# Reordered start-up of the message-filter stage: Vector set-up run through the skewed schedule, buffer clear on GpSimd, ordering through `listed`

A Trainium2 kernel in raw Bass, reviewed for correctness before it was run.

## The reference

~~~python
import numpy as np
import jax
import jax.numpy as jnp
def _softmax(x, axis=-1):
    return jax.nn.softmax(x, axis=axis)
def _gelu(x):
    return jax.nn.gelu(x, approximate=True)
def _silu(x):
    return jax.nn.silu(x)
def _sigmoid(x):
    return jax.nn.sigmoid(x)
def _layernorm(x, axis=-1, eps=1e-05):
    m = jnp.mean(x, axis=axis, keepdims=True)
    v = jnp.var(x, axis=axis, keepdims=True)
    return (x - m) / jnp.sqrt(v + eps)
def _scatter_add(tgt, idx, src, axis=0):
    return tgt.at[idx].add(src)
def _segment_sum(src, seg, n):
    return jax.ops.segment_sum(src, seg, n)
kernel_name = 'mk_gnn_preln_d4_gnn_r8_7b6047'
def setup_inputs(seed: int=0):
    np.random.seed(seed)
    _w = jnp.asarray
    def _rec_inputs():
        import jax
        import jax.numpy as jnp
        _gk = jax.random.key(seed)
        x = -0.000202 + 1 * jax.random.normal(jax.random.fold_in(_gk, 1), (6250, 128), jnp.float32)
        src = jax.random.randint(jax.random.fold_in(_gk, 2), (200000,), 0, 6250, jnp.int32)
        dst = jnp.minimum((6250 * jax.random.uniform(jax.random.fold_in(_gk, 3), (200000,)) ** 2.0).astype(jnp.int32), 49999)
        _o = jnp.argsort(dst, stable=True)
        src = src[_o]
        dst = dst[_o]
        edge_attr_20 = jax.random.uniform(jax.random.fold_in(_gk, 12), (200000, 20), jnp.float32, 0.0, 1)
        edge_type_64 = jax.random.randint(jax.random.fold_in(_gk, 14), (200000,), 0, 64, jnp.int32)
        edge_weight1 = jax.random.uniform(jax.random.fold_in(_gk, 15), (200000, 1), jnp.float32, 0.0, 1)
        return (x, src, dst, edge_attr_20, edge_type_64, edge_weight1)
    x, src, dst, edge_attr_20, edge_type_64, edge_weight1 = _rec_inputs()
    def _L0_gnn_setup():
        import jax, jax.numpy as jnp
        import numpy as np
        N_NODES = 6250
        N_EDGES = 75000
        D_IN = 128
        D_OUT = 128
        EPS = 0.0
        key = jax.random.key(seed)
        kx, ke, k1, k2, k3, k4 = jax.random.split(key, 6)
        x = jax.random.normal(kx, (N_NODES, D_IN), dtype=jnp.float32)
        edge_index = jax.random.randint(ke, (2, N_EDGES), 0, N_NODES, dtype=jnp.int64)
        s1 = 1.0 / np.sqrt(D_IN)
        s2 = 1.0 / np.sqrt(D_OUT)
        W1 = jax.random.uniform(k1, (D_IN, D_OUT), jnp.float32, -s1, s1)
        b1 = jax.random.uniform(k2, (D_OUT,), jnp.float32, -s1, s1)
        W2 = jax.random.uniform(k3, (D_OUT, D_OUT), jnp.float32, -s2, s2)
        b2 = jax.random.uniform(k4, (D_OUT,), jnp.float32, -s2, s2)
        return {'x': x, 'edge_index': edge_index, 'W1': W1, 'b1': b1, 'W2': W2, 'b2': b2}
    _L0_gnn_all = _L0_gnn_setup()
    _L0_gnn_in = {k: v for k, v in _L0_gnn_all.items() if k in ('W1', 'b1', 'W2', 'b2')}
    del _L0_gnn_all
    def _L1_gnn_setup():
        import jax, jax.numpy as jnp
        import numpy as np
        N_ATOMS = 6250
        N_PAIRS = 200000
        F = 128
        NF = 128
        RBF = 20
        LOG2 = float(np.log(2.0))
        def shifted_softplus(x):
            return jax.nn.softplus(x) - LOG2
        key = jax.random.key(seed)
        ks = jax.random.split(key, 12)
        inv = lambda n: 1.0 / np.sqrt(n)
        return {'atomic_embedding': jax.random.normal(ks[0], (N_ATOMS, F), jnp.float32), 'pair_indices': jax.random.randint(ks[1], (2, N_PAIRS), 0, N_ATOMS, jnp.int32), 'f_ij': jax.random.uniform(ks[2], (N_PAIRS, RBF), jnp.float32), 'f_ij_cutoff': jax.random.uniform(ks[3], (N_PAIRS, 1), jnp.float32), 'W_in': jax.random.normal(ks[4], (F, NF), jnp.float32) * inv(F), 'W_f1': jax.random.normal(ks[5], (RBF, NF), jnp.float32) * inv(RBF), 'b_f1': jnp.zeros((NF,), jnp.float32), 'W_f2': jax.random.normal(ks[6], (NF, NF), jnp.float32) * inv(NF), 'b_f2': jnp.zeros((NF,), jnp.float32), 'W_o1': jax.random.normal(ks[7], (NF, F), jnp.float32) * inv(NF), 'b_o1': jnp.zeros((F,), jnp.float32), 'W_o2': jax.random.normal(ks[8], (F, F), jnp.float32) * inv(F), 'b_o2': jnp.zeros((F,), jnp.float32)}
    _L1_gnn_all = _L1_gnn_setup()
    _L1_gnn_in = {k: v for k, v in _L1_gnn_all.items() if k in ('W_in', 'W_f1', 'b_f1', 'W_f2', 'b_f2', 'W_o1', 'b_o1', 'W_o2', 'b_o2')}
    del _L1_gnn_all
    def _L2_gnn_setup():
        import jax, jax.numpy as jnp
        import numpy as np
        N_NODES = 6250
        N_EDGES = 80000
        D = 128
        BN_EPS = 1e-05
        NEG_SLOPE = 0.2
        def _gatv2(x, edge_index, edge_attr, Wl, bl, Wr, br, We, att, bias_out):
            src, dst = (edge_index[0], edge_index[1])
            xl = x @ Wl + bl
            xr = x @ Wr + br
            e = edge_attr @ We
            m = xl[src] + xr[dst] + e
            m = jax.nn.leaky_relu(m, NEG_SLOPE)
            logits = m @ att
            n = x.shape[0]
            mx = jax.ops.segment_max(logits, dst, num_segments=n)
            ex = jnp.exp(logits - mx[dst])
            den = jax.ops.segment_sum(ex, dst, num_segments=n)
            alpha = ex / (den[dst] + 1e-16)
            out = jax.ops.segment_sum(xl[src] * alpha[:, None], dst, num_segments=n)
            return out + bias_out
        key = jax.random.key(seed)
        ks = jax.random.split(key, 8)
        s = 1.0 / np.sqrt(D)
        x = jax.random.normal(ks[0], (N_NODES, D), dtype=jnp.float32)
        edge_index = jax.random.randint(ks[1], (2, N_EDGES), 0, N_NODES, dtype=jnp.int32)
        edge_attr = jax.random.uniform(ks[2], (N_EDGES, 1), dtype=jnp.float32)
        Wl = jax.random.normal(ks[3], (D, D), dtype=jnp.float32) * s
        Wr = jax.random.normal(ks[4], (D, D), dtype=jnp.float32) * s
        We = jax.random.normal(ks[5], (1, D), dtype=jnp.float32) * s
        att = jax.random.normal(ks[6], (D,), dtype=jnp.float32) * s
        return {'x': x, 'edge_index': edge_index, 'edge_attr': edge_attr, 'Wl': Wl, 'bl': jnp.zeros((D,), jnp.float32), 'Wr': Wr, 'br': jnp.zeros((D,), jnp.float32), 'We': We, 'att': att, 'bias_out': jnp.zeros((D,), jnp.float32), 'bn_gamma': jnp.ones((D,), jnp.float32), 'bn_beta': jnp.zeros((D,), jnp.float32)}
    _L2_gnn_all = _L2_gnn_setup()
    _L2_gnn_in = {k: v for k, v in _L2_gnn_all.items() if k in ('Wl', 'bl', 'Wr', 'br', 'We', 'att', 'bias_out', 'bn_gamma', 'bn_beta')}
    del _L2_gnn_all
    def _L3_gnn_setup():
        import jax, jax.numpy as jnp
        import numpy as np
        from jax import lax
        EMBED_DIM = 128
        N_RELATIONS = 64
        N_ENTITIES = 12500
        N_EDGES = 75000
        key = jax.random.key(seed)
        k1, k2, k3, k4, k5, k6 = jax.random.split(key, 6)
        entity_emb = jax.random.normal(k1, (N_ENTITIES, EMBED_DIM), dtype=jnp.float32)
        heads = jax.random.randint(k2, (N_EDGES,), 0, N_ENTITIES)
        rels = jax.random.randint(k3, (N_EDGES,), 0, N_RELATIONS)
        tails = jax.random.randint(k4, (N_EDGES,), 0, N_ENTITIES)
        rel_embed_weight = 0.01 * jax.random.normal(k5, (N_RELATIONS, EMBED_DIM), dtype=jnp.float32)
        xavier = float(np.sqrt(6.0 / (EMBED_DIM + EMBED_DIM)))
        W = jax.random.uniform(k6, (EMBED_DIM, EMBED_DIM), dtype=jnp.float32, minval=-xavier, maxval=xavier)
        return {'entity_emb': entity_emb, 'rel_embed_weight': rel_embed_weight, 'W': W, 'heads': heads, 'rels': rels, 'tails': tails}
    _L3_gnn_all = _L3_gnn_setup()
    _L3_gnn_in = {k: v for k, v in _L3_gnn_all.items() if k in ('rel_embed_weight', 'W')}
    del _L3_gnn_all
    return {'x': x, 'src': src, 'dst': dst, 'edge_attr_20': edge_attr_20, 'edge_type_64': edge_type_64, 'edge_weight1': edge_weight1, 'L0_gnn_W1': _L0_gnn_in['W1'], 'L0_gnn_b1': _L0_gnn_in['b1'], 'L0_gnn_W2': _L0_gnn_in['W2'], 'L0_gnn_b2': _L0_gnn_in['b2'], 'L1_gnn_W_in': _L1_gnn_in['W_in'], 'L1_gnn_W_f1': _L1_gnn_in['W_f1'], 'L1_gnn_b_f1': _L1_gnn_in['b_f1'], 'L1_gnn_W_f2': _L1_gnn_in['W_f2'], 'L1_gnn_b_f2': _L1_gnn_in['b_f2'], 'L1_gnn_W_o1': _L1_gnn_in['W_o1'], 'L1_gnn_b_o1': _L1_gnn_in['b_o1'], 'L1_gnn_W_o2': _L1_gnn_in['W_o2'], 'L1_gnn_b_o2': _L1_gnn_in['b_o2'], 'L2_gnn_Wl': _L2_gnn_in['Wl'], 'L2_gnn_bl': _L2_gnn_in['bl'], 'L2_gnn_Wr': _L2_gnn_in['Wr'], 'L2_gnn_br': _L2_gnn_in['br'], 'L2_gnn_We': _L2_gnn_in['We'], 'L2_gnn_att': _L2_gnn_in['att'], 'L2_gnn_bias_out': _L2_gnn_in['bias_out'], 'L2_gnn_bn_gamma': _L2_gnn_in['bn_gamma'], 'L2_gnn_bn_beta': _L2_gnn_in['bn_beta'], 'L3_gnn_rel_embed_weight': _L3_gnn_in['rel_embed_weight'], 'L3_gnn_W': _L3_gnn_in['W']}
def reference(x, src, dst, edge_attr_20, edge_type_64, edge_weight1, L0_gnn_W1, L0_gnn_b1, L0_gnn_W2, L0_gnn_b2, L1_gnn_W_in, L1_gnn_W_f1, L1_gnn_b_f1, L1_gnn_W_f2, L1_gnn_b_f2, L1_gnn_W_o1, L1_gnn_b_o1, L1_gnn_W_o2, L1_gnn_b_o2, L2_gnn_Wl, L2_gnn_bl, L2_gnn_Wr, L2_gnn_br, L2_gnn_We, L2_gnn_att, L2_gnn_bias_out, L2_gnn_bn_gamma, L2_gnn_bn_beta, L3_gnn_rel_embed_weight, L3_gnn_W):
    import jax
    import jax.numpy as jnp
    def _L0_gnn_ref(x, edge_index, W1, b1, W2, b2):
        import jax, jax.numpy as jnp
        import numpy as np
        N_NODES = 6250
        N_EDGES = 75000
        D_IN = 128
        D_OUT = 128
        EPS = 0.0
        src = edge_index[0]
        dst = edge_index[1]
        agg = jax.ops.segment_sum(x[src], dst, num_segments=N_NODES)
        h = (1.0 + EPS) * x + agg
        h = jax.nn.relu(h @ W1 + b1)
        return h @ W2 + b2
    def _L1_gnn_ref(atomic_embedding, pair_indices, f_ij, f_ij_cutoff, W_in, W_f1, b_f1, W_f2, b_f2, W_o1, b_o1, W_o2, b_o2):
        import jax, jax.numpy as jnp
        import numpy as np
        N_ATOMS = 6250
        N_PAIRS = 200000
        F = 128
        NF = 128
        RBF = 20
        LOG2 = float(np.log(2.0))
        def shifted_softplus(x):
            return jax.nn.softplus(x) - LOG2
        idx_i = pair_indices[0]
        idx_j = pair_indices[1]
        x = atomic_embedding @ W_in
        W_ij = shifted_softplus(f_ij @ W_f1 + b_f1) @ W_f2 + b_f2
        W_ij = W_ij * f_ij_cutoff
        x_ij = x[idx_j] * W_ij
        out = jax.ops.segment_sum(x_ij, idx_i, num_segments=N_ATOMS)
        return shifted_softplus(out @ W_o1 + b_o1) @ W_o2 + b_o2
    def _L2_gnn_ref(x, edge_index, edge_attr, Wl, bl, Wr, br, We, att, bias_out, bn_gamma, bn_beta):
        import jax, jax.numpy as jnp
        import numpy as np
        N_NODES = 6250
        N_EDGES = 80000
        D = 128
        BN_EPS = 1e-05
        NEG_SLOPE = 0.2
        def _gatv2(x, edge_index, edge_attr, Wl, bl, Wr, br, We, att, bias_out):
            src, dst = (edge_index[0], edge_index[1])
            xl = x @ Wl + bl
            xr = x @ Wr + br
            e = edge_attr @ We
            m = xl[src] + xr[dst] + e
            m = jax.nn.leaky_relu(m, NEG_SLOPE)
            logits = m @ att
            n = x.shape[0]
            mx = jax.ops.segment_max(logits, dst, num_segments=n)
            ex = jnp.exp(logits - mx[dst])
            den = jax.ops.segment_sum(ex, dst, num_segments=n)
            alpha = ex / (den[dst] + 1e-16)
            out = jax.ops.segment_sum(xl[src] * alpha[:, None], dst, num_segments=n)
            return out + bias_out
        h = x + _gatv2(x, edge_index, edge_attr, Wl, bl, Wr, br, We, att, bias_out)
        h = jax.nn.gelu(h, approximate=False)
        mean = jnp.mean(h, axis=0)
        var = jnp.mean((h - mean) ** 2, axis=0)
        h = (h - mean) * jax.lax.rsqrt(var + BN_EPS) * bn_gamma + bn_beta
        return h
    def _L3_gnn_ref(entity_emb, rel_embed_weight, W, heads, rels, tails):
        import jax, jax.numpy as jnp
        import numpy as np
        from jax import lax
        EMBED_DIM = 128
        N_RELATIONS = 64
        N_ENTITIES = 12500
        N_EDGES = 75000
        n_entities = entity_emb.shape[0]
        e_h = entity_emb[heads]
        e_t = entity_emb[tails]
        e_r = rel_embed_weight[rels]
        score = jnp.sum(e_t * jnp.tanh(e_h + e_r), axis=-1)
        score_exp = jnp.exp(score - lax.stop_gradient(jnp.max(score)))
        score_sum = jax.ops.segment_sum(score_exp, heads, num_segments=n_entities)
        attn = score_exp / (score_sum[heads] + 1e-10)
        agg = jax.ops.segment_sum(attn[:, None] * e_t, heads, num_segments=n_entities)
        out = (entity_emb + agg) @ W.T
        return jax.nn.leaky_relu(out, negative_slope=0.2)
    edge_index = jnp.stack([src, dst])
    h = jnp.maximum(_layernorm(x, axis=-1), 0.0)
    x = x + _L0_gnn_ref(h, edge_index, L0_gnn_W1, L0_gnn_b1, L0_gnn_W2, L0_gnn_b2)
    h = jnp.maximum(_layernorm(x, axis=-1), 0.0)
    x = x + _L1_gnn_ref(h, edge_index, edge_attr_20, edge_weight1, L1_gnn_W_in, L1_gnn_W_f1, L1_gnn_b_f1, L1_gnn_W_f2, L1_gnn_b_f2, L1_gnn_W_o1, L1_gnn_b_o1, L1_gnn_W_o2, L1_gnn_b_o2)
    h = jnp.maximum(_layernorm(x, axis=-1), 0.0)
    x = x + _L2_gnn_ref(h, edge_index, edge_weight1, L2_gnn_Wl, L2_gnn_bl, L2_gnn_Wr, L2_gnn_br, L2_gnn_We, L2_gnn_att, L2_gnn_bias_out, L2_gnn_bn_gamma, L2_gnn_bn_beta)
    h = jnp.maximum(_layernorm(x, axis=-1), 0.0)
    x = x + _L3_gnn_ref(h, L3_gnn_rel_embed_weight, L3_gnn_W, src, edge_type_64, dst)
    return x
_drawn_inputs = setup_inputs
def setup_inputs(seed=0):
    import zlib
    import numpy as np
    out = dict(_drawn_inputs(seed))
    spreads = {'L1_gnn_b_f1': (0.0, 0.1),
     'L1_gnn_b_f2': (0.0, 0.1),
     'L1_gnn_b_o1': (0.0, 0.652),
     'L1_gnn_b_o2': (0.0, 0.441),
     'L2_gnn_bl': (0.0, 0.344),
     'L2_gnn_br': (0.0, 2.0),
     'L2_gnn_bias_out': (0.0, 0.323),
     'L2_gnn_bn_gamma': (1.0, 0.2),
     'L2_gnn_bn_beta': (0.0, 0.469)}
    factors = {'L0_gnn_b1': 8.0,
     'L0_gnn_b2': 4.681,
     'L2_gnn_Wr': 8.0,
     'L2_gnn_We': 29.925,
     'L2_gnn_att': 2.751,
     'L3_gnn_rel_embed_weight': 193.827}
    for name, (base, spread) in spreads.items():
        noise = np.random.default_rng([zlib.crc32(name.encode()), seed]).standard_normal(out[name].shape)
        drawn = base * np.exp(spread * noise) if base else spread * noise
        out[name] = jnp.asarray(drawn.astype(out[name].dtype))
    for name, factor in factors.items():
        out[name] = (out[name] * factor).astype(out[name].dtype)
    return out
~~~

## The kernel before

This version passed the check below.

Parts that the change does not touch are left out, as marked.

~~~python
from contextlib import ExitStack
import concourse.bass as bass
from concourse import mybir
F32 = mybir.dt.float32
BF16 = mybir.dt.bfloat16
I32 = mybir.dt.int32
ALU = mybir.AluOpType
ACT = mybir.ActivationFunctionType
AX = mybir.AxisListType.X
P = 128
NODES = 6250
D = 128
EDGES = 200000
RBF = 20
NTYPE = 64
LOG2 = 0.6931471805599453
WIN = (NODES + P - 1) // P
WP = WIN + 1
LAST = NODES - (WIN - 1) * P
KG = 4
GE = KG * P
U = 4
NG = (EDGES // GE + 1 + WIN + U - 1) // U * U
T = 10
NCH = (EDGES + GE + P * T - 1) // (P * T)
J = NCH * T
EP = P * J
FULL = EDGES // J
REST = EDGES - FULL * J
RW = 4
C_WT, C_SRC, C_DST, C_TYPE = 0, 1, 2, 3
TURNS = NG // (2 * U)
MW = 132
PACK = 9
M_SRC, M_DST, M_TYPE, M_BASE = 128, 129, 130, 131
NOWHERE = WP * P
BIG = 2.0 ** 100
LOW = -(2.0 ** 90)
FAR = float(1 << 22)
NL = NG + 5 * U
ATTR_PARTS = [slice(i * EDGES // 8, (i + 1) * EDGES // 8) for i in range(8)]
LOADS = 6
CREDIT = 16
GP = NL // KG
EARLY = 31
NGA = (EDGES // GE + 2 * U) // (2 * U) * (2 * U)
LAG = NG - NGA
LASTG = EDGES // GE
# ... lines 49 to 60 left out
def program(nc, x, src, dst, attr, etype, weight, W1, b1, W2, b2, W_in, W_f1, b_f1, W_f2, b_f2,
# ... lines 62 to 64 left out
    def sb(stack, name, shape, dt=F32):
        return stack.enter_context(nc.sbuf_tensor(name, shape, dt))
    def pb(stack, name, shape, dt=F32):
        return stack.enter_context(nc.psum_tensor(name, shape, dt))
    def sem(name, stack=top):
        return stack.enter_context(nc.semaphore(name))
    def dram(name, shape, dt=F32):
        return nc.dram_tensor(name, shape, dt, kind="Internal").ap()
    with top:
# ... lines 74 to 118 left out
        linked = [0]
        def link(eng, ins):
            linked[0] += 1
            ins.then_inc(chain, 1)
            eng.wait_ge(chain, linked[0])
        k = Kit()
# ... lines 125 to 177 left out
        with nc.sbuf_tensor("right", [P, WIN, D + 2], F32) as right:
# ... lines 179 to 189 left out
class Kit:
    pass
def split3(nc, link, hi, mid, lo, source, rest):
    link(nc.vector.tensor_copy(hi, source))
    link(nc.vector.tensor_tensor(rest, source, hi, ALU.subtract))
# ... lines 195 to 197 left out
def pack_edges(k, kept):
# ... lines 199 to 205 left out
    NB = len(BLOCKS)
# ... lines 207 to 211 left out
    with ExitStack() as own:
# ... lines 213 to 263 left out
        with nc.Block() as block:
# ... lines 265 to 297 left out
            def _(pool):
                pool.iota(iota_i[:, :], pattern=[[1, P]], base=0, channel_multiplier=0).then_inc(made, 1)
                pool.iota(part_i[:, :], pattern=[[0, 1]], base=0, channel_multiplier=1).then_inc(made, 1)
                pool.iota(k.part_row[:, :], pattern=[[0, 1]], base=0, channel_multiplier=1).then_inc(made, 1)
                pool.memset(k.ident[:, :], 0.0).then_inc(made, 1)
                pool.memset(k.before[:, :], 1.0).then_inc(made, 1)
                pool.wait_ge(made, 5)
# ... lines 305 to 313 left out
                for i, col in ((1, C_DST), (0, C_SRC), (2, C_TYPE)):
                    pool.wait_ge(end_in[i], 48)
                    nc.gpsimd.tensor_copy(ri[:, :, col], ends[i][:, :]).then_inc(packed, 1)
                pool.wait_ge(end_in[3], 48)
                nc.gpsimd.tensor_copy(rec[:, :, C_WT], e_wt[:, :]).then_inc(packed, 1)
                for i in range(NB):
                    w, n = BLOCKS[i]
                    pool.wait_ge(normed, i + 1)
                    nc.gpsimd.tensor_copy(near[:, w:w + n, 0:D], hs[:, w:w + n, :]).then_inc(high, 1)
                split_weights(pool, 0)
            @block.scalar
# ... lines 325 to 371 left out
            def _(dve):
# ... lines 373 to 386 left out
                nc.vector.memset(k.ones[:, :], 1.0).then_inc(cast, 1)
                nc.vector.tensor_copy(k.ident_b[:, :], k.ident[:, :]).then_inc(cast, 1)
                nc.vector.tensor_scalar(k.own_b[:, :], k.ident[:, :], BIG, None, ALU.mult)
                nc.vector.memset(k.far_b[:, :], -BIG / P)
# ... lines 391 to 434 left out
                for i in range(NB):
                    for w in range(4 * i, min(4 * i + 4, WIN)):
                        dve.wait_ge(told, max(w - 1, 0))
                        nc.vector.tensor_scalar(seen[w % 2][:, :], win[0][:, :], float(w), None, ALU.is_equal).then_inc(counted, 1)
                    w, n = BLOCKS[i]
                    hi, mid, lo = (near[:, w:w + n, p * D:(p + 1) * D] for p in range(3))
# ... lines 441 to 472 left out
        PART = 16 * 4
        def if_mixed(eng):
            return eng.If(eng.value_load(mixed_i[0:1, 0:1], min_val=0, max_val=1) > 0)
        with nc.Block() as block:
# ... lines 477 to 481 left out
            def _(dve):
                with if_mixed(dve):
# ... lines 484 to 492 left out
                    for w in range(WP):
                        dve.wait_ge(ranked, 2 + 4 * w)
                        nc.vector.tensor_scalar(seen[0][:, :], win[0][:, :], float(w), None, ALU.is_equal).then_inc(ranked, 1)
                        dve.wait_ge(ranked, 3 + 4 * w)
                        nc.vector.tensor_tensor_scan(ranks[:, :], k.ones_b[:, 0:1].to_broadcast([P, J]), seen[0][:, :],
# ... lines 498 to 544 left out
            def _(pool):
                with if_mixed(pool):
# ... lines 547 to 560 left out
                    with pool.Fori(0, NCH, 1) as c:
                        pool.wait_ge(wt_back, c * 16 + 16)
                        nc.gpsimd.tensor_copy(e_wt[:, bass.ds(c * T, T)], part[:, :, C_WT]).then_inc(wt_free, 1)
                    pool.wait_ge(wt_free, NCH + 1)
                    split_weights(pool, 4)
# ... lines 566 to 654 left out
TILES = 7
BLOCKS = [(w, min(4, WIN - w)) for w in range(0, WIN, 4)]
def by_window(t, n):
    return t[:, 0:n * D].rearrange("p (w d) -> p w d", d=D)
def sum_nodes(k):
# ... lines 660 to 666 left out
    NB = len(BLOCKS)
# ... lines 668 to 750 left out
def lift_messages(k, plus, minus):
# ... lines 752 to 755 left out
    NB = len(BLOCKS)
# ... lines 757 to 809 left out
def add_messages(k, plus, minus):
# ... lines 811 to 813 left out
    NB = len(BLOCKS)
# ... lines 815 to 1017 left out
def lagged(eng, stages, counts, turn, total, lag):
# ... lines 1019 to 1040 left out
    for n in range(total - edge, total):
        step(n)
def skewed(eng, *stages, counts=None, turn=U, total=NG, exact=False, first=None):
    most = max(lead for lead, _ in stages)
    for n in range(-most, 0):
# ... lines 1046 to 1082 left out
def pair_group(eng, k, o, n):
    return numbers(k, eng, k.plan[o][0:1, 1, bass.ds(n, 1)], NGA, 1)[0]
def pairs_until(eng, k, o, group):
    return numbers(k, eng, k.plan[o][0:1, 2, bass.ds(group, 1)], NG + CREDIT, CREDIT - 1)[0] & 511
def in_order(group):
    return group & 511
def slot_of(group, slots=2 * U):
    return (group + (slots - 1)) & (slots - 1)
def sum_targets(k):
    nc = k.nc
    LOAD, SENT, FREE = 10, 3, 0
    FETCH, HOT, SUM, ADD = 6, 2, 1, 0
    TAKE, ATTR, HIDDEN, POSITIVE, SOFT, STORE = 10, 7, 6, 5, 1, 0
    S, H = 2 * U, U
# ... lines 1097 to 1105 left out
    with ExitStack() as own:
# ... lines 1107 to 1138 left out
        with nc.Block() as block:
            @block.sync
            def _(sp):
# ... lines 1142 to 1146 left out
                def plan_pairs():
                    sp.wait_ge(listed, 1)
                    for i, t in enumerate(lists.p_i[0]):
                        sp.dma_start(k.pair_lists[0, i, :].rearrange("(p q) -> p q", p=GP), t[:, :]).then_inc(pairs_out, 16)
                    for i, t in enumerate((lists.pbase[0], lists.pgroup[0])):
                        sp.dma_start(k.pair_bases[0, i, :].rearrange("(p q) -> p q", p=GP), t[:, :]).then_inc(pairs_out, 16)
                    sp.wait_ge(pairs_out, 80)
                    sp.dma_start(plan[:, :, :], k.pair_lists[0:1, :, :]).then_inc(planned, 16)
                    sp.dma_start(base[:, :], k.pair_bases[0, 0:1, :].broadcast_to([P, NL])).then_inc(planned, 16)
                    sp.wait_ge(planned, 32)
                def send(g, a):
                    sp.wait_ge(gathered[a % S], slot_count(now, g, a, 16 * KG, s_gather[a % S]))
# ... lines 1159 to 1186 left out
            def _(dve):
                now = Counts(dve)
                dve.wait_ge(numbered, 1)
                lists.of_pairs(dve, 0).then_inc(listed, 1)
                nc.vector.memset(cur[:, :, :], 0.0)
                nc.vector.memset(pos[:, :], 0.0)
# ... lines 1193 to 1205 left out
                nc.vector.scalar_tensor_tensor(by_turn(k.src_base), sums_ps[:, 0:WP], -1.0, k.first[1][:, :], ALU.add, ALU.add)
                dve.wait_ge(planned, 32)
                nc.vector.memset(same[:, 0:1], 0.0)
                k.link(dve, nc.vector.tensor_tensor(same[:, 1:], base[:, 1:], base[:, 0:NL - 1], ALU.is_equal))
                start(dve, rel_ready, onehot_ready, added, positive_ready, soft_ready)
                def one_hot(g, a):
                    u, h = a % S, a % H
                    dve.wait_ge(ends_in[u], slot_count(now, g, a, 16))
                    wait(dve, now, summed, g, a, H)
                    nc.vector.tensor_scalar(rel[:, h, :], ends[:, u, :, C_DST].bitcast(I32), base[:, bass.ds(g + a, 1)],
                                            None, ALU.subtract).then_inc(rel_ready, 1)
                    wait(dve, now, rel_ready, g, a)
                    for q in range(KG):
                        last = nc.vector.tensor_scalar(hot[:, h, q, :], k.iota_b[:, :], rel[:, h, q:q + 1], None, ALU.is_equal)
                    last.then_inc(onehot_ready, 1)
                def add(g, a):
                    u = a % U
# ... lines 1223 to 1265 left out
            def _(act):
                now = Counts(act)
                for w in range(EARLY, WP + 1):
                    act.wait_ge(signed, w - EARLY)
                    nc.scalar.activation(junk, k.src_win[:, :], ACT.Sign, bias=k.half_less[:, w:w + 1],
                                         accum_out=k.signs[:, w:w + 1]).then_inc(signed, 1)
                act.wait_ge(planned, 32)
                start(act, kept, attrT_ready, size_ready, exps_ready, logs_ready)
                moved = act.snap(act.value_load(k.mixed_i[0:1, 0:1], min_val=0, max_val=1) * EP)
# ... lines 1275 to 1277 left out
                def keep(g, a):
# ... lines 1279 to 1282 left out
                    w = pair_window(act, k, 0, g + a)
                    nc.scalar.activation(k.acc[:, w, 0:D], cur[:, a % U, :].unsqueeze(1), ACT.Copy).then_inc(kept, 1)
                def take(g, a):
                    if over(g, a):
# ... lines 1287 to 1327 left out
            def _(pe):
# ... lines 1329 to 1331 left out
                nc.tensor.matmul(sums_ps[:, WP:2 * WP], k.ones[:, :], lists.own_count[:, :], start=True, stop=True).then_inc(totalled, 1)
                pe.wait_ge(planned, 32)
                start(pe, summed, attr_turned, hidden_ready)
                def total(g, a):
                    group = pair_group(pe, k, 0, g + a)
                    slot = slot_of(group) * KG
                    pe.wait_ge(arrived, in_order(group))
                    wait(pe, now, onehot_ready, g, a)
                    wait(pe, now, added, g, a, 2)
                    for q in range(KG):
# ... lines 1342 to 1366 left out
def sum_messages(k):
    nc, o = k.nc, 1
    LOAD, HOT, SUM, ADD = 6, 2, 1, 0
    S, H = 2 * U, U
# ... lines 1371 to 1375 left out
    with ExitStack() as own:
# ... lines 1377 to 1379 left out
        with nc.Block() as block:
# ... lines 1381 to 1406 left out
            def _(dve):
# ... lines 1408 to 1410 left out
                start(dve, onehot_ready, added)
                def one_hot(g, a):
                    u = a % S
                    in_sem, since = (by_pool[u], s_pool[u]) if u % 2 else (loads_in[u], s_load[u])
                    dve.wait_ge(in_sem, now(g, since + 16 * (a // S + 1), 16 // S))
                    wait(dve, now, summed, g, a, H)
                    nc.vector.scalar_tensor_tensor(
                        hot[:, a % H, :, :], k.iota_b[:, :].unsqueeze(1).to_broadcast(spread), k.gbase[:, bass.ds(g + a, 1)],
                        rows[:, u, :, M_SRC].bitcast(I32).unsqueeze(2).to_broadcast(spread), ALU.add, ALU.is_equal)\
                        .then_inc(onehot_ready, 1)
                def add(g, a):
                    u = a % U
# ... lines 1423 to 1429 left out
            def _(act):
                now = Counts(act)
                start(act, kept)
                def keep(g, a):
# ... lines 1434 to 1437 left out
                    w = window(act, k, o, g + a)
                    nc.scalar.activation(k.acc[:, w, 0:D], cur[:, a % U, :].unsqueeze(1), ACT.Copy).then_inc(kept, 1)
                skewed(act, (ADD, keep), counts=now, turn=S)
            @block.tensor
            def _(pe):
                now = Counts(pe)
                start(pe, summed)
                def total(g, a):
                    u = a % S
                    wait(pe, now, onehot_ready, g, a)
                    wait(pe, now, added, g, a, 2)
                    for q in range(KG):
# ... lines 1450 to 1455 left out
def filter_messages(k):
    nc = k.nc
    HOT, TURN, FILTER, MESSAGE = 5, 4, 1, 0
    LOAD, SENT, FREE, S = 7, 3, 0, 2 * U
# ... lines 1460 to 1467 left out
    with ExitStack() as own:
# ... lines 1469 to 1474 left out
        rest, split = sb("rest", [3, D]), [sb(f"b_{n}", [3, D], BF16) for n in ("hi", "mid", "lo")]
        pad = k.staging[0:spare // 8, 0:MW].unsqueeze(1)
        pad_i = pad[:, :, :].bitcast(I32)
        hot_ps, far_ps, filter_ps = k.psum[0].bitcast(BF16)[:, 0:GE], k.psum[4:6], k.psum[6:8]
        rows_in = [k.sem(f"f_rows_in{u}", own) for u in range(S)]
        padded, planned, arrived, freed, listed, list_out, list_in = (
            k.sem("f_" + n, own) for n in ("padded", "planned", "arrived", "freed", "listed", "list_out", "list_in"))
        lists = k.group_lists
        over = lambda g, a: isinstance(g, int) and a > LASTG
        def slot_count(now, g, a, each, base=0):
            return now(g, base + each * (a // S + 1), each // S)
        with nc.Block() as block:
            @block.sync
            def _(sp):
                now = Counts(sp)
                sp.dma_start(group[:, :], k.pair_bases[0, 1:2, :].broadcast_to([P, NL])).then_inc(planned, 16)
                sp.sem_inc(freed, S)
                sp.wait_ge(padded, 3)
                sp.dma_start(k.mrec[EP - spare:EP, :].rearrange("(p j) c -> p j c", j=8), pad[:, :, :].to_broadcast([spare // 8, 8, MW]))\
                    .then_inc(padded, 16)
                sp.wait_ge(planned, 16)
                def place(g, a):
                    if over(g, a):
                        return
                    u = a % S
                    sp.dma_start(pos[:, u, :], k.epos[bass.ds((g + a) * GE, GE), :].rearrange("(p q) c -> p (q c)", q=KG))\
                        .then_inc(loads_in[u], 16)
                def done(g, a):
                    if over(g, a):
                        return
                    sp.wait_ge(message_ready, pairs_until(sp, k, 0, g + a))
                    sp.sem_inc(arrived, 1)
                def free(g, a):
                    if over(g, a):
                        return
                    sp.wait_ge(scattered[a % S], slot_count(now, g, a, 16 * KG, s_scatter[a % S]))
                    sp.sem_inc(freed, 1)
                skewed(sp, (SENT, done), (FREE, free), (S, place), counts=now, turn=S, total=NGA, exact=True)
                sp.wait_ge(padded, 19)
            @block.gpsimd
            def _(pool):
                now = Counts(pool)
                def scatter(g, a):
                    if over(g, a):
                        return
                    u = a % S
                    pool.wait_ge(loads_in[u], slot_count(now, g, a, 16, s_load[u]))
                    pool.wait_ge(arrived, now(g, a + 1))
                    pool.sem_inc(k.begun, 1)
                    for q in range(KG):
                        pool.indirect_dma_start(
                            k.mrec[:, :], bass.IndirectOffsetOnAxis(ap=pos[:, u, q:q + 1], axis=0), msg[:, u * KG + q, :], None)\
                            .then_inc(scattered[u], 16)
                skewed(pool, (0, scatter), counts=now, turn=S, total=NGA, exact=True)
            @block.vector
            def _(dve):
                now = Counts(dve)
                nc.vector.memset(pad[:, :, :], 0.0).then_inc(padded, 1)
                dve.wait_ge(padded, 1)
                nc.vector.memset(pad_i[:, :, M_SRC:M_SRC + 1], NOWHERE)
                nc.vector.memset(pad_i[:, :, M_BASE:M_BASE + 1], NOWHERE).then_inc(padded, 1)
                nc.vector.tensor_copy(pad_i[:, :, M_DST:M_DST + 1], k.part_row[0:spare // 8, :].unsqueeze(1)).then_inc(padded, 1)
                split3(nc, lambda ins: k.link(dve, ins), split[0][:, :], split[1][:, :], split[2][:, :], b_f2[0:3, :], rest[:, :])
                parts = k.bf2[:, :].rearrange("p (q d) -> p q d", d=D)
                chosen = lambda i: split[i][:, :].unsqueeze(1).to_broadcast([3, KG, D])
                k.link(dve, nc.vector.tensor_scalar(parts, chosen(0), k.ident[0:3, 0:1], None, ALU.mult))
                for i in (1, 2):
                    k.link(dve, nc.vector.scalar_tensor_tensor(parts, chosen(i), k.ident[0:3, i:i + 1], parts, ALU.mult, ALU.add))
                k.link(dve, nc.vector.memset(far[:, :, :], 0.0))
                k.link(dve, nc.vector.memset(msg[:, :, :], 0.0))
                dve.wait_ge(planned, 16)
                nc.vector.memset(same[:, 0:1], 0.0)
                k.link(dve, nc.vector.tensor_tensor(same[:, 1:], group[:, 1:], group[:, 0:NL - 1], ALU.is_equal))
                start(dve, rel_ready, onehot_ready, carried, message_ready)
                def one_hot(g, a):
                    u, s = a % U, a % S
                    dve.wait_ge(rows_in[s], slot_count(now, g, a, 32))
                    nc.vector.tensor_scalar(rel[:, s, :], rows[:, s, :, C_DST].bitcast(I32), base[:, bass.ds(g + a, 1)], None,
                                            ALU.subtract).then_inc(rel_ready, 1)
                    wait(dve, now, rel_ready, g, a)
                    wait(dve, now, onehot_turned, g, a, U)
                    for q in range(KG):
                        last = nc.vector.tensor_scalar(hot[:, u, q, :], k.iota_b[:, :], rel[:, s, q:q + 1], None, ALU.is_equal)
                    last.then_inc(onehot_ready, 1)
                def message(g, a):
                    s, b = a % S, a % 2
                    group_now = pair_group(dve, k, 0, g + a)
                    slot = slot_of(group_now) * KG
                    dve.wait_ge(freed, in_order(group_now))
                    wait(dve, now, message_ready, g, a, 1)
                    nc.vector.tensor_copy(msg[:, bass.ds(slot, KG), M_SRC:M_SRC + 3].bitcast(I32), rows[:, s, :, C_SRC:C_SRC + 3].bitcast(I32))
                    nc.vector.tensor_scalar(msg[:, bass.ds(slot, KG), M_BASE:M_BASE + 1].bitcast(I32), rows[:, s, :, C_SRC:C_SRC + 1].bitcast(I32),
                                            (1 << 18) - P, None, ALU.bitwise_and)
                    wait(dve, now, far_ready, g, a)
                    nc.vector.scalar_tensor_tensor(far[:, b, :], far[:, 1 - b, :], same[:, bass.ds(g + a, 1)], far_ps[b],
                                                   ALU.mult, ALU.add).then_inc(carried, 1)
                    wait(dve, now, filter_ready, g, a)
                    wait(dve, now, carried, g, a)
                    for q in range(KG):
                        span = slice(q * D, (q + 1) * D)
                        last = nc.vector.scalar_tensor_tensor(msg[:, bass.ds(slot + q, 1), 0:D].rearrange("p a d -> p (a d)"), filter_ps[b][:, span],
                                                              rows[:, s, q, C_WT:C_WT + 1], far[:, b, span], ALU.mult, ALU.mult)
                    last.then_inc(message_ready, 1)
                skewed(dve, (HOT, one_hot), (MESSAGE, message), counts=now, turn=S)
                lists.of_groups(dve, 1).then_inc(listed, 1)
                lists.of_pairs(dve, 1).then_inc(listed, 1)
                dve.wait_ge(list_in, 64)
                nc.vector.memset(k.gsame[:, 0:1], 0.0)
                nc.vector.memset(k.pfresh[1][:, 0:1], 0.0)
                k.link(dve, nc.vector.tensor_tensor(k.gsame[:, 1:], k.gbase[:, 1:], k.gbase[:, 0:NL - 1], ALU.is_equal))
                k.link(dve, nc.vector.tensor_tensor(k.pfresh[1][:, 1:], k.pbase[1][:, 1:], k.pbase[1][:, 0:NL - 1], ALU.is_equal))
                k.link(dve, nc.vector.tensor_scalar(k.pfresh[1][:, :], k.pfresh[1][:, :], -BIG, BIG, ALU.mult, ALU.add))
            @block.scalar
            def _(act):
                now = Counts(act)
                start(act, onehotT_ready)
                moved = act.snap(act.value_load(k.mixed_i[0:1, 0:1], min_val=0, max_val=1) * EP)
                def load(g, a):
                    u = a % S
                    wait(act, now, message_ready, g, a, S)
                    group_now = pair_group(act, k, 0, g + a)
                    fetch_rows = k.erec[bass.ds(moved + (group_now - 1) * GE, GE), :]
                    act.dma_start(rows[:, u, :, :].rearrange("p q c -> p (q c)"), fetch_rows.rearrange("(p q) c -> p (q c)", q=KG))\
                        .then_inc(rows_in[u], 16)
                    act.dma_start(soft[:, u, :], k.softs[bass.ds(group_now, 1), :, :].rearrange("a p c -> p (a c)"))\
                        .then_inc(rows_in[u], 16)
                def turn(g, a):
                    wait(act, now, onehot_turned, g, a)
                    nc.scalar.activation(hot_t[:, a % U, :], hot_ps, ACT.Copy).then_inc(onehotT_ready, 1)
                skewed(act, (TURN, turn), (LOAD, load), counts=now, turn=S)
                for u in range(S):
                    act.wait_ge(rows_in[u], 32 * len(range(u, NG + LOAD, S)))
                act.wait_ge(listed, 1)
                for i, t in enumerate((lists.gw_i[1], lists.gs_i[1])):
                    act.dma_start(k.lists[1, i, :].rearrange("(p q) -> p q", p=GP), t[:, :]).then_inc(list_out, 16)
                act.dma_start(k.bases[1, :].rearrange("(p q) -> p q", p=GP), lists.gb[1][:, :]).then_inc(list_out, 16)
                act.wait_ge(listed, 2)
                for i, t in enumerate(lists.p_i[1][0:3]):
                    act.dma_start(k.pair_lists[1, i, :].rearrange("(p q) -> p q", p=GP), t[:, :]).then_inc(list_out, 16)
                act.dma_start(k.pair_bases[1, 0, :].rearrange("(p q) -> p q", p=GP), lists.pbase[1][:, :]).then_inc(list_out, 16)
                act.wait_ge(list_out, 112)
                act.wait_ge(filter_ready, CREDIT + NG)
                act.dma_start(k.glist[:, :, :], k.lists[1, :, :].rearrange("(a i) g -> a i g", a=1)).then_inc(list_in, 16)
                act.dma_start(k.gbase[:, :], k.bases[1:2, :].broadcast_to([P, NL])).then_inc(list_in, 16)
                act.dma_start(k.plan[1][:, :, :], k.pair_lists[1:2, 0:3, :]).then_inc(list_in, 16)
                act.dma_start(k.pbase[1][:, :], k.pair_bases[1, 0:1, :].broadcast_to([P, NL])).then_inc(list_in, 16)
            @block.tensor
            def _(pe):
                now = Counts(pe)
                pe.wait_ge(planned, 16)
                start(pe, onehot_turned, far_ready, filter_ready)
                def turn(g, a):
                    wait(pe, now, onehot_ready, g, a)
                    wait(pe, now, onehotT_ready, g, a, 1)
                    for q in range(KG):
                        last = nc.tensor.transpose(hot_ps[:, q * P:(q + 1) * P], hot[:, a % U, q, :], k.ident_b[:, :])
                    last.then_inc(onehot_turned, 1)
                def filters(g, a):
                    u, b, s = a % U, a % 2, a % S
                    w = pair_window(pe, k, 0, g + a)
                    wait(pe, now, message_ready, g, a, 2)
                    wait(pe, now, onehotT_ready, g, a)
                    for q in range(KG):
                        span = slice(q * P, (q + 1) * P)
                        for part in range(3):
                            last = nc.tensor.matmul(far_ps[b][:, span], hot_t[:, u, span], k.near[:, w, part * D:(part + 1) * D]
                                                    .rearrange("p a d -> p (a d)"), start=part == 0, stop=part == 2)
                    last.then_inc(far_ready, 1)
                    pe.wait_ge(rows_in[s], slot_count(now, g, a, 32))
                    nc.tensor.matmul(filter_ps[b], k.ones_b[0:3, :], k.bf2[:, :], start=True, stop=False, skip_group_check=True)
                    for q in range(KG):
                        last = nc.tensor.matmul(filter_ps[b][:, q * D:(q + 1) * D], soft[:, s, q * P:(q + 1) * P], w_f2[:, :],
                                                start=False, stop=q == KG - 1, skip_group_check=True)
                    last.then_inc(filter_ready, 1)
                skewed(pe, (TURN, turn), (FILTER, filters), counts=now, turn=S)
    for u in range(S):
        k.since.passed(16 * len(range(u, LASTG + 1, S)), loads_in[u])
        k.since.passed(16 * KG * len(range(u, LASTG + 1, S)), scattered[u])
def near_rows(pe, k, o, g, ps, hot_t, ready, value, stop=True):
    nc = k.nc
    w = window(pe, k, o, g)
    pe.wait_ge(ready, value)
    for q in range(KG):
        for part in range(3):
            last = nc.tensor.matmul(ps[:, q * D:(q + 1) * D], hot_t[:, q * P:(q + 1) * P], k.near[:, w, part * D:(part + 1) * D]
                                    .rearrange("p a d -> p (a d)"), start=part == 0, stop=stop and part == 2)
    return last
def gat_edges(k):
    nc, o = k.nc, 0
    LOAD, HERE, WEIGHT, WEIGHED, SENT, FREE = 12, 10, 8, 7, 6, 0
    COLS, KEYS, HOT, NEAR, SCORE, JOIN, MAX, SUM, ADD = 8, 7, 6, 5, 4, 3, 2, 1, 0
    S, H, R = 2 * U, 2 * U, 4 * U
    stages = Stages(k, dict(cols_ready=COLS, keys_spread=KEYS, keys_taken=KEYS, onehotT_ready=HOT, near_ready=NEAR,
                            in1=SCORE, scores=SCORE, joined=JOIN, rested=JOIN, parted=JOIN, parts_turned=JOIN, parts_taken=JOIN,
                            spread=MAX, group_max=MAX, exp_in=MAX,
                            carried=MAX, weighed=MAX, shrink=MAX, prob_turned=MAX, prob_ready=SUM, summed=SUM, added=ADD, kept=ADD))
    (cols_ready, keys_spread, keys_taken, onehotT_ready, near_ready, in1, scores, joined, rested, parted, parts_turned, parts_taken,
     spread, group_max, exp_in, carried, weighed, shrink, prob_turned, prob_ready, summed, added, kept) = stages.sems
    wait, start = stages.wait, stages.start
    records_in, rows_here, rows_free, weights_here = (k.stage[n] for n in ("records_in", "rows_here", "rows_free", "weights_here"))
    We, att = k.wide["We"][0], k.wide["att"][0]
    base, fresh = k.pbase[o], k.pfresh[o]
    XW = D + 4
    with ExitStack() as own:
# ... lines 1679 to 1704 left out
        with nc.Block() as block:
# ... lines 1706 to 1747 left out
            def _(dve):
# ... lines 1749 to 1769 left out
                def columns(g, a):
                    group = pair_group(dve, k, o, g + a)
                    dve.wait_ge(records_in, in_order(group))
                    row = rows[:, bass.ds(slot_of(group, R), 1), :, C_DST].bitcast(I32)
                    nc.vector.tensor_scalar(rel[:, a % S, :], flat(row), base[:, bass.ds(g + a, 1)], None, ALU.subtract)\
# ... lines 1775 to 1780 left out
                def meet(g, a):
                    b = a % 2
                    group = pair_group(dve, k, o, g + a)
                    slot = bass.ds(slot_of(group), 1)
                    dve.wait_ge(rows_here, in_order(group))
                    nc.vector.scalar_tensor_tensor(line[:, b, :], flat(rows[:, bass.ds(slot_of(group, R), 1), :, C_WT]), even[:, :], flat(far[:, slot, :, D + 1]),
                                                   ALU.mult, ALU.add)
                    wait(dve, now, near_ready, g, a)
                    met = near_ps[b].rearrange("p (q d) -> p q d", d=D)
                    nc.vector.tensor_tensor(met, met, far[:, slot, :, 0:D].rearrange("p a q d -> p (a q) d"), ALU.add).then_inc(in1, 1)
                def score_edges(g, a):
                    b = a % 2
# ... lines 1793 to 1797 left out
                def join(g, a):
# ... lines 1799 to 1801 left out
                    nc.vector.tensor_tensor(score[:, b, 0, :], raw[:, b, :], line[:, b, :], ALU.add).then_inc(joined, 1)
                def rest(g, a):
                    b = a % 2
                    wait(dve, now, joined, g, a)
# ... lines 1806 to 1831 left out
            def _(act):
# ... lines 1833 to 1844 left out
                def carry(g, a):
# ... lines 1846 to 1848 left out
                    nc.scalar.activation(before[:, u:u + 1], cur[:, (u - 1) % U, D + 1:D + 2], ACT.Identity,
                                         bias=fresh[:, bass.ds(g + a, 1)]).then_inc(carried, 1)
                def take_keys(g, a):
                    wait(act, now, keys_spread, g, a)
                    wait(act, now, onehotT_ready, g, a, 2)
                    nc.scalar.activation(keys[:, a % 2, :], key_ps, ACT.Copy).then_inc(keys_taken, 1)
                def weigh(g, a):
# ... lines 1856 to 1858 left out
                    wait(act, now, added, g, a, U)
                    wait(act, now, carried, g, a)
                    nc.scalar.activation(factor[:, u:u + 1], before[:, u:u + 1], ACT.Exp, scale=-1.0,
                                         bias=cur[:, u, D + 1:D + 2]).then_inc(shrink, 1)
                def keep(g, a):
# ... lines 1864 to 1867 left out
                    w = pair_window(act, k, o, g + a)
                    nc.scalar.activation(k.acc[:, w, 0:D + 2], cur[:, a % U, 0:D + 2].unsqueeze(1), ACT.Copy).then_inc(kept, 1)
                skewed(act, (SUM, take_prob), (MAX, carry), (KEYS, take_keys), (MAX, weigh), (JOIN, take_parts), (ADD, keep),
                       counts=now, turn=S)
            @block.tensor
            def _(pe):
# ... lines 1874 to 1883 left out
                def rows_near(g, a):
# ... lines 1885 to 1887 left out
                    slot = bass.ds(slot_of(group), 1)
                    pe.wait_ge(weights_here, group)
                    wait(pe, now, scores, g, a, 2)
                    wait(pe, now, onehotT_ready, g, a)
# ... lines 1892 to 1933 left out
def relation(k):
    nc, o = k.nc, 1
    LOAD, HERE, SENT, FREE = 12, 10, 5, 0
    COLS, KEYS, HOT, NEAR, SCORE, MAX, WEIGH, ADD = 7, 6, 5, 4, 3, 2, 1, 0
    S, H, R = 2 * U, 2 * U, 4 * U
# ... lines 1939 to 1946 left out
    XW = D + 4
    with ExitStack() as own:
# ... lines 1949 to 1967 left out
        with nc.Block() as block:
# ... lines 1969 to 2001 left out
            def _(dve):
# ... lines 2003 to 2007 left out
                def columns(g, a):
                    u, f = a % S, bass.ds(g + a, 1)
                    group = pair_group(dve, k, o, g + a)
                    dve.wait_ge(records_in, in_order(group))
                    row = lambda c: flat(rows[:, bass.ds(slot_of(group, R), 1), :, c - M_SRC])
                    nc.vector.tensor_scalar(rel[:, u, :], row(M_SRC), base[:, f], None, ALU.subtract)
# ... lines 2014 to 2023 left out
                def score_edges(g, a):
                    u, b = a % S, a % 2
                    group = pair_group(dve, k, o, g + a)
                    slot = bass.ds(slot_of(group), 1)
                    dve.wait_ge(rows_here, in_order(group))
                    wait(dve, now, edge_term, g, a)
                    wait(dve, now, scores, g, a, 1)
# ... lines 2031 to 2063 left out
            def _(act):
# ... lines 2065 to 2090 left out
                def keep(g, a):
# ... lines 2092 to 2095 left out
                    w = pair_window(act, k, o, g + a)
                    nc.scalar.activation(k.acc[:, w, 0:D + 2], cur[:, a % S, 0:D + 2].unsqueeze(1), ACT.Copy).then_inc(kept, 1)
                skewed(act, (WEIGH, share_out), (KEYS, take_keys), (NEAR, terms), (MAX, exps), (ADD, keep), counts=now, turn=S)
            @block.tensor
# ... lines 2100 to 2147 left out
def normalize_nodes(k):
# ... lines 2149 to 2152 left out
    NB = len(BLOCKS)
# ... lines 2154 to 2248 left out
def plain_rows(k):
# ... lines 2250 to 2252 left out
    NB = len(BLOCKS)
    with ExitStack() as own:
        mean2, gap, var, root, shift = (k.sb(own, "plain_" + n, [P, WIN]) for n in ("mean2", "gap", "var", "root", "shift"))
        rest = k.sb(own, "plain_rest", [P, 2, 4 * D])
        with nc.Block() as block:
# ... lines 2258 to 2295 left out
            def _(pool):
                for i in range(NB):
                    w, n = BLOCKS[i]
                    pool.wait_ge(normed, n0 + i + 1)
                    nc.gpsimd.tensor_copy(k.near[:, w:w + n, 0:D], hs[:, w:w + n, :]).then_inc(high, 1)
    k.since.passed(3, rooted)
    k.since.passed(NB, normed, high)
    k.since.passed(16 * (NB + 1), row_out)
def relation_nodes(k):
# ... lines 2305 to 2308 left out
    NB = len(BLOCKS)
    with ExitStack() as own:
# ... lines 2311 to 2313 left out
        with nc.Block() as block:
# ... lines 2315 to 2361 left out
            def _(pe):
                pe.wait_ge(rooted, q + 1)
                nc.tensor.transpose(k.psum[0][0:1, 0:P], col[:, :], k.ident[:, :]).then_inc(based, 1)
                pe.wait_ge(rooted, q + 2)
                nc.tensor.matmul(k.psum[1][:, 0:1], k.ones[0:1, :], row[:, :], start=True, stop=True).then_inc(based, 1)
# ... lines 2367 to 2397 left out
_INS = ["x", "src", "dst", "edge_attr_20", "edge_type_64", "edge_weight1", "L0_gnn_W1", "L0_gnn_b1", "L0_gnn_W2",
# ... lines 2399 to 2401 left out
def kernel(**inputs):
# ... lines 2403 to 2407 left out
    for name in _INS:
# ... lines 2409 to 2411 left out
        args.append(nc.dram_tensor("in_" + name, a.shape, mybir.dt.from_np(a.dtype), kind="ExternalInput").ap())
    args.append(nc.dram_tensor("out_nodes", (NODES, D), F32, kind="ExternalOutput").ap())
# ... lines 2414 to 2417 left out
~~~

## The change

The filter stage used to hold its pipeline until the Vector engine had split the bias, cleared buffers and built the `same` mask. The credits are now released at once, so row loads and the first one-hots no longer wait for that work. The set-up becomes a function passed to `skewed` as `first`, and GpSimd clears `msg` in parallel. The semaphore `listed` gains two early counts that tell Vector and TensorE the set-up is done, and the later list waits move up by two.

~~~diff
--- before.py
+++ after.py
@@ -1513,8 +1513,9 @@
                 sp.wait_ge(padded, 19)
             @block.gpsimd
             def _(pool):
                 now = Counts(pool)
+                nc.gpsimd.memset(msg[:, :, :], 0.0).then_inc(listed, 1)
                 def scatter(g, a):
                     if over(g, a):
                         return
                     u = a % S
@@ -1528,25 +1529,14 @@
                 skewed(pool, (0, scatter), counts=now, turn=S, total=NGA, exact=True)
             @block.vector
             def _(dve):
                 now = Counts(dve)
+                start(dve, rel_ready, onehot_ready, carried, message_ready)
                 nc.vector.memset(pad[:, :, :], 0.0).then_inc(padded, 1)
                 dve.wait_ge(padded, 1)
                 nc.vector.memset(pad_i[:, :, M_SRC:M_SRC + 1], NOWHERE)
                 nc.vector.memset(pad_i[:, :, M_BASE:M_BASE + 1], NOWHERE).then_inc(padded, 1)
                 nc.vector.tensor_copy(pad_i[:, :, M_DST:M_DST + 1], k.part_row[0:spare // 8, :].unsqueeze(1)).then_inc(padded, 1)
-                split3(nc, lambda ins: k.link(dve, ins), split[0][:, :], split[1][:, :], split[2][:, :], b_f2[0:3, :], rest[:, :])
-                parts = k.bf2[:, :].rearrange("p (q d) -> p q d", d=D)
-                chosen = lambda i: split[i][:, :].unsqueeze(1).to_broadcast([3, KG, D])
-                k.link(dve, nc.vector.tensor_scalar(parts, chosen(0), k.ident[0:3, 0:1], None, ALU.mult))
-                for i in (1, 2):
-                    k.link(dve, nc.vector.scalar_tensor_tensor(parts, chosen(i), k.ident[0:3, i:i + 1], parts, ALU.mult, ALU.add))
-                k.link(dve, nc.vector.memset(far[:, :, :], 0.0))
-                k.link(dve, nc.vector.memset(msg[:, :, :], 0.0))
-                dve.wait_ge(planned, 16)
-                nc.vector.memset(same[:, 0:1], 0.0)
-                k.link(dve, nc.vector.tensor_tensor(same[:, 1:], group[:, 1:], group[:, 0:NL - 1], ALU.is_equal))
-                start(dve, rel_ready, onehot_ready, carried, message_ready)
                 def one_hot(g, a):
                     u, s = a % U, a % S
                     dve.wait_ge(rows_in[s], slot_count(now, g, a, 32))
                     nc.vector.tensor_scalar(rel[:, s, :], rows[:, s, :, C_DST].bitcast(I32), base[:, bass.ds(g + a, 1)], None,
@@ -1574,9 +1564,21 @@
                         span = slice(q * D, (q + 1) * D)
                         last = nc.vector.scalar_tensor_tensor(msg[:, bass.ds(slot + q, 1), 0:D].rearrange("p a d -> p (a d)"), filter_ps[b][:, span],
                                                               rows[:, s, q, C_WT:C_WT + 1], far[:, b, span], ALU.mult, ALU.mult)
                     last.then_inc(message_ready, 1)
-                skewed(dve, (HOT, one_hot), (MESSAGE, message), counts=now, turn=S)
+                def set_up():
+                    split3(nc, lambda ins: k.link(dve, ins), split[0][:, :], split[1][:, :], split[2][:, :], b_f2[0:3, :], rest[:, :])
+                    parts = k.bf2[:, :].rearrange("p (q d) -> p q d", d=D)
+                    chosen = lambda i: split[i][:, :].unsqueeze(1).to_broadcast([3, KG, D])
+                    k.link(dve, nc.vector.tensor_scalar(parts, chosen(0), k.ident[0:3, 0:1], None, ALU.mult))
+                    for i in (1, 2):
+                        k.link(dve, nc.vector.scalar_tensor_tensor(parts, chosen(i), k.ident[0:3, i:i + 1], parts, ALU.mult, ALU.add))
+                    k.link(dve, nc.vector.memset(far[:, :, :], 0.0))
+                    dve.wait_ge(planned, 16)
+                    nc.vector.memset(same[:, 0:1], 0.0)
+                    nc.vector.tensor_tensor(same[:, 1:], group[:, 1:], group[:, 0:NL - 1], ALU.is_equal).then_inc(listed, 1)
+                    dve.wait_ge(listed, 2)
+                skewed(dve, (HOT, one_hot), (MESSAGE, message), counts=now, turn=S, first=set_up)
                 lists.of_groups(dve, 1).then_inc(listed, 1)
                 lists.of_pairs(dve, 1).then_inc(listed, 1)
                 dve.wait_ge(list_in, 64)
                 nc.vector.memset(k.gsame[:, 0:1], 0.0)
@@ -1603,13 +1605,13 @@
                     nc.scalar.activation(hot_t[:, a % U, :], hot_ps, ACT.Copy).then_inc(onehotT_ready, 1)
                 skewed(act, (TURN, turn), (LOAD, load), counts=now, turn=S)
                 for u in range(S):
                     act.wait_ge(rows_in[u], 32 * len(range(u, NG + LOAD, S)))
-                act.wait_ge(listed, 1)
+                act.wait_ge(listed, 3)
                 for i, t in enumerate((lists.gw_i[1], lists.gs_i[1])):
                     act.dma_start(k.lists[1, i, :].rearrange("(p q) -> p q", p=GP), t[:, :]).then_inc(list_out, 16)
                 act.dma_start(k.bases[1, :].rearrange("(p q) -> p q", p=GP), lists.gb[1][:, :]).then_inc(list_out, 16)
-                act.wait_ge(listed, 2)
+                act.wait_ge(listed, 4)
                 for i, t in enumerate(lists.p_i[1][0:3]):
                     act.dma_start(k.pair_lists[1, i, :].rearrange("(p q) -> p q", p=GP), t[:, :]).then_inc(list_out, 16)
                 act.dma_start(k.pair_bases[1, 0, :].rearrange("(p q) -> p q", p=GP), lists.pbase[1][:, :]).then_inc(list_out, 16)
                 act.wait_ge(list_out, 112)
@@ -1633,8 +1635,10 @@
                     u, b, s = a % U, a % 2, a % S
                     w = pair_window(pe, k, 0, g + a)
                     wait(pe, now, message_ready, g, a, 2)
                     wait(pe, now, onehotT_ready, g, a)
+                    if isinstance(g, int) and a == 0:
+                        pe.wait_ge(listed, 2)
                     for q in range(KG):
                         span = slice(q * P, (q + 1) * P)
                         for part in range(3):
                             last = nc.tensor.matmul(far_ps[b][:, span], hot_t[:, u, span], k.near[:, w, part * D:(part + 1) * D]
~~~

## The check

The check is the build for the chip, then a run in the instruction-level simulator with its race detector on. The run must end, and the outputs must be finite and agree with the reference within bounds. The ways it can end:

A. it passes
B. a data race: two accesses to the same memory (SBUF, PSUM or DRAM) that nothing orders, a PSUM bank conflict among them
C. a semaphore race: a wait that different increments can meet, or an increment or clear that is not ordered with a wait and can change what the wait sees
D. deadlock or hang: instructions wait on each other for ever, whether the build finds the cycle, the simulator stops, or the run times out
E. NaN or inf turns up in an output or on the way
F. wrong values: finite, but they differ from the reference by more than the check allows
G. a read of memory that was never written or still holds another tile's data, or an access out of bounds
H. the build refuses the kernel: no space, an operand or instruction that the hardware rules do not allow, or a check of the builder such as low-precision accumulation
I. the chip stops the program with an error

## The review, before the run

**`listed`, the semaphore with new duties.** It has four increments: the Pool memset of `msg`, the Vector `tensor_tensor` into `same`, `of_groups` and `of_pairs`.
- The first two are unordered with each other. A wait for 2 needs both, because the third comes only after the Vector loop.
- That loop cannot finish before TensorE has passed its own wait, since `message` waits on `far_ready` and `filter_ready`.
- `act.wait_ge(listed, 3)` and `(listed, 4)` are then met only by `of_groups` and `of_pairs`. Both old waits moved by two.

**`k.bf2`.** Vector writes it and TensorE reads it in the bias matmul. The old order came from set-up preceding every `onehot_ready`, and that is gone. The replacement is `pe.wait_ge(listed, 2)` under `isinstance(g, int) and a == 0`.
- FILTER has lead 1, so `filters` for group 0 falls in the Python prologue at n = -1.
- `over` compares `a` alone with LASTG when `g` is an int, so int calls carry g = 0. The guard therefore fires once, on the first filter.
- Each `bf2` write is linked and waited on before the instruction that raises `listed`. Later trips follow in program order.

**`msg`.** Pool writes it once. `message` writes it after `dve.wait_ge(listed, 2)` at the end of `set_up`. The scatter DMA reads it after `arrived`, which follows `message_ready`. That chain closes both the write-write and the write-read order.

**`far` and `same`.** The `far` memset is linked. The `same` mask ends with an increment that Vector itself waits for. The column-0 memset precedes that instruction on the same engine, as before. `message` has lead 0, so its first call is in the main loop.

**Deadlock in the prologue.** Suppose `first` runs after the five calls `one_hot(0..4)`.
- `one_hot(4)` needs `onehot_turned` for group 0 and the rows of load 4.
- Load 4 follows ScalarE `turn(1)`. That needs TensorE `turn(1)`, which needs `one_hot(1)` and ScalarE `turn(0)`.
- TensorE reaches `filters(0)` only after `turn(3)`, so its block on `listed` holds none of these back.
- Loads 0 to 7 pass on credit. Load 8 needs message 0, which comes after set-up.
- If `first` runs before the prologue, the order is essentially the old one. No cycle either way.

**Earlier start of loads and one-hots.** `start(dve, ...)` now precedes set-up, so `rows`, `soft`, `rel`, `hot` and `hot_t` may be written before `b_f2`, `group` and `split` have been read. This is safe if those are separate allocations. The lines shown allocate `rest` and `split` on their own and put `pad` in `k.staging`. The allocation of `group` is not shown. `one_hot` reads `base`, which no DMA in this block writes, so it does not need `planned`.

**Pool writing early.** The previous stage's bytes may lie under `msg`. Other engines already write at block entry, for example SP's `group` DMA, so entry is evidently ordered.

**`chain`.** Only Vector calls `k.link` in this block. The count advances in trace order, so moving the calls into `set_up` is safe if `first` is called once, outside the hardware loop.

**Other counts.** `padded` still reaches 3 + 16 = 19. `planned`, `rows_in`, `list_out` = 112 and `list_in` = 64 are unchanged.

**Shapes and numerics.** The operations are the same. The Pool memset is an SBUF fp32 clear, which the GpSimd page allows. No PSUM use changed.

**Least trust.** The hidden body of `skewed`: where `first` is called, and that it takes no argument. After that, a hidden alias of `group` with a loop buffer.

Chances: A 0.86, B 0.05, C 0.02, D 0.03, E 0.005, F 0.01, G 0.01, H 0.01, I 0.005.

Forecast: A.

## The result

The version passed the check. It also gave the right result on a Trainium2 chip.

## Which parts matter

Each of these was run through the same check:

- the change without its part at lines 1537 to 1548 (from `split3(nc, lambda ins: k.link(dve, ins), split[0][:, :], split[1][:, :`) of the kernel before: failed with a data race ("RaceCondition: Single-core race (core 0) / WRITE(hs) without proper synchronization with prior op WRITE(hs) which is Pool instruction #1605, but this WRITE is only synchronized with Pool instructions through #1604. / Prior Instruction I-13223 :  PL Memset out=[dt.float32@hs_set:[[6272, 128], [1, 4224]]] mode=Const constant=0  update:S[f_listed]++1")
- the change without its part at lines 1578 to 1578 (from `skewed(dve, (HOT, one_hot), (MESSAGE, message), counts=now, turn=S)`) of the kernel before: failed with a data race ("RaceCondition: Single-core race (core 0) / WRITE(hs) without proper synchronization with prior op WRITE(hs) which is Pool instruction #1605, but this WRITE is only synchronized with Pool instructions through #1604. / Prior Instruction I-13223 :  PL Memset out=[dt.float32@hs_set:[[6272, 128], [1, 4224]]] mode=Const constant=0  update:S[f_listed]++1")
- the change without its part at lines 1611 to 1637 (from `act.wait_ge(listed, 2)`) of the kernel before: read memory that it had not written, or went out of bounds ("RuntimeError: Attempt to read data for sbuf tensor bf2 (id: 40) accessed memory that's uninitialized")

## Why

The change moves three things off the path in front of the pipeline and replaces the old program-order guarantee with counts on `listed`. Each replacement sits where the old guarantee was lost, and the runs with parts left out confirm the main ones.

**`msg`.** GpSimd now clears it at the head of its queue, with `.then_inc(listed, 1)`. Vector first writes `msg` in `message`, after `dve.wait_ge(listed, 2)` at the end of `set_up`.

Without the changed `skewed` line, neither `set_up` nor its wait exists. That run failed with a write-write race against the Pool memset carrying `f_listed`. The memset's `[1, 4224]` run equals 8 × 4 × 132, the size of `msg`. `message` copies into `msg` before it waits on `far_ready`, so an unordered write is there before TensorE's wait for a `listed` of 2 could matter.

With the old set-up block left in place, the same prior memset is named. The old Vector memset of `msg` fits as the second writer, although the message does not name it.

**`k.bf2`.** In the old order every one-hot followed the set-up, so TensorE could not reach the bias matmul early. Now `start` and the early one-hots come before `set_up`. The order comes from `pe.wait_ge(listed, 2)` in `filters`, under `isinstance(g, int) and a == 0`.

The run without that part read `bf2` uninitialised. This also shows where `first` is called. TensorE reaches that matmul only after `onehotT_ready` for group 0, which needs `one_hot(0)`. The `bf2` writes are linked, so a `set_up` ahead of `one_hot(0)` would have finished them. So `set_up` runs after at least `one_hot(0)`, and TensorE's wait is what holds it back.

One wait suffices. TensorE issues in order, so later calls come behind it.

**`far` and `same`.** Both are written in `set_up` before Vector's own wait for 2 and read in `message`, whose lead is 0. The last write into `same` carries the increment, in place of the former link.

**Counts on `listed`.** Two increments arrive early in either order, and every early wait asks for both. `of_groups` and `of_pairs` make 3 and 4, after the Vector loop, and ScalarE waits for 3 and 4. Had those waits stayed at 1 and 2, the set-up increments would have met them and the list stores could have read unwritten lists. That slip on its own is not run: the run that kept the old wait for 2 stopped earlier, at `bf2`.

**No cycle.** TensorE's wait stands in `filters(0)`, behind its first turns. Vector reaches `set_up` on one-hots and turns that do not need `filters(0)`. Inside, `set_up` waits only on its own links and its own increment of `listed`, the `group` load and the Pool memset, and none of these waits on TensorE. The passing run bears this out.

Not settled: the whole body of `skewed`, the exact trip at which `first` is called, and whether ScalarE's moved waits are each needed.

## On a chip

This version gave the right result on a Trainium2 chip, as the result states. The run with TensorE's wait left out is reported from the simulator alone, which stopped at the read of `bf2`; what a chip would return for such an early read was not measured. The Vector engine page of the Trainium skill warns that program order alone does not protect a read after a write on that engine, which is why the links and the wait for a `listed` of 2 carry weight there.

## The review in hindsight

The forecast was right. The deciding step was the `k.bf2` item: "The old order came from set-up preceding every `onehot_ready`, and that is gone", followed by the check that the guarded wait fires before the first bias matmul. The run without that wait failed at exactly that read. The `msg` item likewise named Vector's wait for 2 as what closes the write-write order, and the run without `set_up` raced there.

The review left open whether `first` runs before or after the first one-hots and worked both cases. That was prudent, since the body of `skewed` is left out.

One step was weaker than its wording: "so entry is evidently ordered" was argued from other engines writing other buffers at block entry. That shows a habit of the kernel, not an order for the bytes under `msg`. The race detector's pass supplied the missing support.

## What to carry to other kernels

When set-up is moved behind the release of a pipeline's credits, list every buffer it writes and find, for each reader, on another engine or on the same one, the wait that orders it after the write. When a clear moves to another engine with no barrier between, the old engine's first write to that buffer needs a wait that orders it after the clear, and an old clear left in place counts as such a write. When early increments are added to a semaphore already in use, raise every later wait by the same number, let early waits ask for all the early increments together, and check that no later increment can come before the early ones are all in.
